# A change to a kernel

A Trainium2 kernel in raw Bass. Each change is traced through the code before it is run; then its result is given, and at the end why.

## The inputs

From the reference program:

~~~python
kernel_name = 'mk_conv_seq_d1_conv_nchw512_r2_c1aab3'
_drawn_inputs = setup_inputs
def setup_inputs(seed: int=0):
    np.random.seed(seed)
    _w = jnp.asarray
    def _rec_inputs():
        import jax
        import jax.numpy as jnp
        _gk = jax.random.key(seed)
        x = 7.22e-05 + 1 * jax.random.normal(jax.random.fold_in(_gk, 1), (4, 256, 32, 32), jnp.float32)
        return x
    x = _rec_inputs()
    def _L0_conv_setup():
        import jax, jax.numpy as jnp
        import numpy as np
        C = 256
        CQK = C // 8
        key = jax.random.key(seed)
        ks = jax.random.split(key, 7)
        s = 0.02
        x = jax.random.normal(ks[0], (4, C, 32, 32), dtype=jnp.float32)
        Wq = jax.random.normal(ks[1], (CQK, C), dtype=jnp.float32) * s
        bq = jnp.zeros((CQK,), dtype=jnp.float32)
        Wk = jax.random.normal(ks[2], (CQK, C), dtype=jnp.float32) * s
        bk = jnp.zeros((CQK,), dtype=jnp.float32)
        Wv = jax.random.normal(ks[3], (C, C), dtype=jnp.float32) * s
        bv = jnp.zeros((C,), dtype=jnp.float32)
        return {'x': x, 'Wq': Wq, 'bq': bq, 'Wk': Wk, 'bk': bk, 'Wv': Wv, 'bv': bv}
    _L0_conv_all = _L0_conv_setup()
    _L0_conv_in = {k: v for k, v in _L0_conv_all.items() if k in ('Wq', 'bq', 'Wk', 'bk', 'Wv', 'bv')}
    del _L0_conv_all
    return {'x': x, 'L0_conv_Wq': _L0_conv_in['Wq'], 'L0_conv_bq': _L0_conv_in['bq'], 'L0_conv_Wk': _L0_conv_in['Wk'], 'L0_conv_bk': _L0_conv_in['bk'], 'L0_conv_Wv': _L0_conv_in['Wv'], 'L0_conv_bv': _L0_conv_in['bv']}
def setup_inputs(seed=0):
    import zlib
    import numpy as np
    out = dict(_drawn_inputs(seed))
    spreads = {'L0_conv_bq': (0.0, 0.8), 'L0_conv_bk': (0.0, 0.8), 'L0_conv_bv': (0.0, 0.1)}
    factors = {'L0_conv_Wq': 4.268, 'L0_conv_Wk': 4.042, 'L0_conv_Wv': 3.241}
    for name, (base, spread) in spreads.items():
        noise = np.random.default_rng([zlib.crc32(name.encode()), seed]).standard_normal(out[name].shape)
        drawn = base * np.exp(spread * noise) if base else spread * noise
        out[name] = jnp.asarray(drawn.astype(out[name].dtype))
    for name, factor in factors.items():
        out[name] = (out[name] * factor).astype(out[name].dtype)
    return out
~~~

## The kernel

This version passes the check below.

~~~python
from contextlib import ExitStack
import concourse.bass as bass
from concourse import mybir
def nonlocal_attention(nc, x, wqk_t, bias_qk, wv_t, bv, out):
    fp32 = mybir.dt.float32
    fp32r = mybir.dt.float32r
    ALU = mybir.AluOpType
    ACT = mybir.ActivationFunctionType
    AX = mybir.AxisListType
    P = 128
    BATCH, C, N = x.shape
    CQK = C // 8
    CT = C // P
    HALF = N // 2
    JT = N // P
    TH = JT // 2
    VT = HALF // C
    PER = 2 * JT
    RING = 8
    AHEAD = 2
    SHIFT = 3 * CQK
    K_A = SHIFT
    K_B = SHIFT + 2
    DMA = 16
    LOAD_PRODUCTS = 8
    WAIT_PRODUCTS = 8
    HI, LO = 0, 1
    QUARTER = N // 4
    LOW, FIRST_LOW = 0, 1
    LOW_BLOCKS = {LOW: (1, 3), FIRST_LOW: (1, 2, 3)}
    CUT_BY_ACT = (0, 9, 11)
    SPLIT_BY_POOL = (0, 9, 11, 13)
    S, QK, V, ROW = "scores", "project q, k", "project v", "shifts to rows"
    FRONT = {0: (S, 6, 0), 1: (S, 7, 0), 2: (QK, 0, 1), 3: (QK, 1, 1),
             7: (S, 0, 1), 8: (S, 1, 1), 9: (S, 2, 1), 10: (S, 3, 1), 11: (V, 0, 1),
             12: (S, 4, 1), 14: (S, 5, 1), 15: (V, 1, 1)}
    SLOT = {item[:2]: n % 2 for n, item in enumerate(FRONT.values())}
    ROWS = {5: (ROW, 1, 0), 13: (ROW, 0, 1)}
    CUT_X = (5, 6, 7, 8)
    SPLIT_X = 12
    x_v = x.rearrange("b (t p) n -> b p t n", p=P)
    out_v = out.rearrange("b (t p) n -> b p t n", p=P)
    ctx = ExitStack()
    with ctx:
        def sb(name, shape, dt=fp32):
            return ctx.enter_context(nc.sbuf_tensor(name, shape, dt))
        def sem(name):
            return ctx.enter_context(nc.semaphore(name))
        x_sb = sb("x_sb", [P, BATCH, CT, N])
        x_hi = sb("x_hi", [P, 2, CT, N], fp32r)
        x_lo = sb("x_lo", [P, 2, CT, N], fp32r)
        wqk = sb("wqk", [P, CT, P])
        wqk_hi = sb("wqk_hi", [P, CT, P], fp32r)
        wqk_lo = sb("wqk_lo", [P, CT, P], fp32r)
        wqk_pair = sb("wqk_pair", [P, CT, P], fp32r)
        qk_rest = sb("qk_rest", [P, N])
        wv = sb("wv", [P, CT, C])
        wv_hi = sb("wv_hi", [P, CT, C], fp32r)
        wv_lo = sb("wv_lo", [P, CT, C], fp32r)
        bias = sb("bias", [P, 2])
        lo_rows = sb("lo_rows", [P, 2])
        lo_bias = sb("lo_bias", [P, 2])
        idle = sb("idle", [P, HALF], mybir.dt.bfloat16)
        bv_sb = sb("bv_sb", [P, CT])
        eye = sb("eye", [P, P])
        eye_r = sb("eye_r", [P, P], fp32r)
        ones = sb("ones", [P, N])
        qk_cut = sb("qk_cut", [P, N], fp32r)
        qk_parts = sb("qk_parts", [P, N], fp32r)
        q_a = sb("q_a", [P, N], fp32r)
        k_a = sb("k_a", [P, N], fp32r)
        q_b = sb("q_b", [P, N], fp32r)
        k_b = sb("k_b", [P, N], fp32r)
        v_hi = sb("v_hi", [P, JT, C], fp32r)
        v_lo = sb("v_lo", [P, JT, C], fp32r)
        dump = sb("dump", [P, 2, N])
        negmax = sb("negmax", [P, JT])
        rowsum = sb("rowsum", [P, JT])
        logsum = sb("logsum", [P, JT])
        shift = sb("shift", [P, JT])
        shift_parts = sb("shift_parts", [P, JT, 2], fp32r)
        w_full = sb("w_full", [P, RING, HALF])
        w_hi = sb("w_hi", [P, RING, HALF], fp32r)
        w_lo = sb("w_lo", [P, RING, HALF], fp32r)
        o_sb = sb("o_sb", [P, 2, CT, HALF])
        acc = ctx.enter_context(nc.psum_tensor("acc", [P, CT, HALF], fp32))
        st = ctx.enter_context(nc.psum_tensor("st", [P, 2, HALF], fp32))
        slot = [ctx.enter_context(nc.psum_tensor(f"slot{i}", [P, N], fp32)) for i in range(2)]
        x0_in = [sem(f"x0_in{i}") for i in range(4)]
        x1_in = sem("x1_in")
        x_in = sem("x_in")
        wqk_in = sem("wqk_in")
        wv_in = sem("wv_in")
        bias_in = sem("bias_in")
        bv_in = sem("bv_in")
        consts = sem("consts")
        eye_made = sem("eye_made")
        ones_put = sem("ones_put")
        wcut = sem("wcut")
        wsplit = sem("wsplit")
        pair_made = sem("pair_made")
        qk_rested = sem("qk_rested")
        wv_split = sem("wv_split")
        x0_cut = sem("x0_cut")
        x0_split = sem("x0_split")
        x1_cut = sem("x1_cut")
        x1_split = sem("x1_split")
        x_cut = sem("x_cut")
        x_split = sem("x_split")
        q_put = sem("q_put")
        q_hi_put = [sem("q_hi_put0"), sem("q_hi_put1")]
        k_lo_put = sem("k_lo_put")
        k_hi_put = sem("k_hi_put")
        qk_ready = sem("qk_ready")
        qk_cut_done = sem("qk_cut_done")
        qk_split = sem("qk_split")
        qa_in = [sem("qa_in0"), sem("qa_in1")]
        ka_in = [sem("ka_in0"), sem("ka_in1")]
        qb_in = [sem("qb_in0"), sem("qb_in1")]
        q_dup_in = [sem("q_dup_in0"), sem("q_dup_in1")]
        k_dup_in = [sem("k_dup_in0"), sem("k_dup_in1")]
        kb_in = [sem("kb_in0"), sem("kb_in1")]
        scores_ready = sem("scores_ready")
        negmax_ready = sem("negmax_ready")
        rowsum_ready = sem("rowsum_ready")
        logsum_ready = sem("logsum_ready")
        shift_full = sem("shift_full")
        shift_cut = sem("shift_cut")
        shift_ready = sem("shift_ready")
        row_ready = sem("row_ready")
        row_put = sem("row_put")
        v_ready = sem("v_ready")
        v_cut = sem("v_cut")
        v_split = sem("v_split")
        st_ready = sem("st_ready")
        exp_done = sem("exp_done")
        w_cut_act = sem("w_cut_act")
        w_cut_dve = sem("w_cut_dve")
        w_split_pool = sem("w_split_pool")
        w_split_dve = sem("w_split_dve")
        av_done = sem("av_done")
        acc0_ready = sem("acc0_ready")
        acc_read = sem("acc_read")
        out_sent = [sem("out_sent0"), sem("out_sent1")]
        PRE = RING
        def cols(h):
            return slice(h * HALF, (h + 1) * HALF)
        def front(s, more):
            what, k, image = (FRONT | ROWS).get(s, (None, 0, 0))
            return (what, k, image) if image == 0 or more else (None, 0, 0)
        def place(s, b):
            return b + s // PER, s % PER // JT, s % JT
        def quarter(i):
            return slice(i * QUARTER, (i + 1) * QUARTER)
        def flat(banks):
            return banks[:, :, :].rearrange("p i n -> p (i n)")
        FIRST_HOME = {0: flat(acc), 1: slot[0][:, :], 2: flat(st), 3: flat(acc), 4: slot[1][:, :], 5: slot[0][:, :]}
        def s_home(t, first):
            return FIRST_HOME[t] if first else slot[SLOT[S, t]][:, :]
        def v_home(i, first):
            if first:
                return (slot[1][:, cols(1)], slot[0][:, cols(0)], st[:, 1, :], acc[:, 0, :])[i]
            return slot[SLOT[V, i // 2]][:, cols(i % 2)]
        def made(mine, b, tile):
            return len(mine) * (b + tile // PER) + sum(j <= tile % PER for j in mine)
        def last_ring(mine):
            return sum(j >= PER - RING for j in mine)
        CUT_BY_DVE = [j for j in range(PER) if j not in CUT_BY_ACT]
        SPLIT_BY_DVE = [j for j in range(PER) if j not in SPLIT_BY_POOL]
        def wait_w_cut(engine, b, tile):
            if tile % PER in CUT_BY_ACT:
                engine.wait_ge(w_cut_act, made(CUT_BY_ACT, b, tile))
            else:
                engine.wait_ge(w_cut_dve, made(CUT_BY_DVE, b, tile))
        def wait_w_split(engine, b, tile):
            if tile % PER in SPLIT_BY_POOL:
                engine.wait_ge(w_split_pool, last_ring(SPLIT_BY_POOL) + made(SPLIT_BY_POOL, b, tile))
            else:
                engine.wait_ge(w_split_dve, last_ring(SPLIT_BY_DVE) + made(SPLIT_BY_DVE, b, tile))
        def blocks(engine, dst, row, src_row, h, done):
            engine.dma_start(dst[row * CQK:(row + 1) * CQK, cols(h)].bitcast(fp32),
                             qk_parts[src_row * CQK:(src_row + 1) * CQK, cols(h)].bitcast(fp32)).then_inc(done, DMA)
        block = ctx.enter_context(nc.Block())
        @block.sync
        def _(sp):
            for h in range(2):
                sp.sem_inc(out_sent[h], 1)
            sp.dma_start(wqk[:, :, :], wqk_t.rearrange("(t p) m -> p t m", p=P)).then_inc(wqk_in, DMA)
            for i in range(4):
                sp.dma_start(x_sb[:, 0, :, quarter(i)], x_v[0, :, :, quarter(i)]).then_inc(x0_in[i], DMA)
            sp.dma_start(wv[:, :, :], wv_t.rearrange("(t p) m -> p t m", p=P)).then_inc(wv_in, DMA)
            sp.dma_start(x_sb[:, 1, :, :], x_v[1]).then_inc(x1_in, DMA)
            def first_stacks(b):
                sp.wait_ge(scores_ready, JT * b)
                for h in range(2):
                    sp.wait_ge(kb_in[h], DMA * b)
                    sp.wait_ge(qb_in[h], DMA * b)
                for h in range(2):
                    sp.wait_ge(qk_cut_done, 2 * b + h + 1)
                    blocks(sp, k_a, 0, 1, h, ka_in[h])
                    blocks(sp, q_a, 0, 0, h, qa_in[h])
                    sp.wait_ge(qk_split, 2 * b + h - 1)
                    blocks(sp, k_a, 1, 3, h, ka_in[h])
                    blocks(sp, q_a, 2, 2, h, qa_in[h])
            def second_stack(dst, src, h, done):
                sp.dma_start(dst[0:SHIFT, cols(h)].bitcast(fp32), src[0:SHIFT, cols(h)].bitcast(fp32)).then_inc(done, DMA)
            for h in range(2):
                sp.wait_ge(k_lo_put, h + 1)
                sp.wait_ge(k_hi_put, h + 1)
                second_stack(k_b, k_a, h, kb_in[h])
                sp.wait_ge(q_put, h + 1)
                sp.wait_ge(q_hi_put[h], 1)
                second_stack(q_b, q_a, h, qb_in[h])
            for b in range(2, BATCH):
                sp.dma_start(x_sb[:, b, :, :], x_v[b]).then_inc(x_in, DMA)
                sp.wait_ge(x_in, DMA * (b - 1))
            def send(b, h):
                sp.wait_ge(acc_read, 2 * (2 * b + h) + 4)
                sp.dma_start(out_v[b, :, :, cols(h)], o_sb[:, h, :, :]).then_inc(out_sent[h], DMA)
            for b in range(BATCH - 1):
                first_stacks(b + 1)
                sp.wait_ge(st_ready, PER * b + JT)
                sp.wait_ge(qa_in[0], 2 * DMA * (b + 1))
                sp.wait_ge(q_dup_in[0], DMA * (b + 1))
                second_stack(q_b, q_a, 0, qb_in[0])
                send(b, 0)
                sp.wait_ge(st_ready, PER * b + JT + TH)
                sp.wait_ge(ka_in[0], 2 * DMA * (b + 1))
                sp.wait_ge(k_dup_in[0], DMA * (b + 1))
                second_stack(k_b, k_a, 0, kb_in[0])
                sp.wait_ge(st_ready, PER * b + PER)
                sp.wait_ge(ka_in[1], 2 * DMA * (b + 1))
                sp.wait_ge(k_dup_in[1], DMA * (b + 1))
                second_stack(k_b, k_a, 1, kb_in[1])
                sp.wait_ge(qa_in[1], 2 * DMA * (b + 1))
                sp.wait_ge(q_dup_in[1], DMA * (b + 1))
                second_stack(q_b, q_a, 1, qb_in[1])
                send(b, 1)
            send(BATCH - 1, 0)
            for c in range(CT):
                sp.wait_ge(acc_read, 4 * BATCH + 1 + c)
                sp.dma_start(out_v[BATCH - 1, :, c, cols(1)], o_sb[:, 1, c, :]).then_inc(out_sent[1], DMA)
            for h in range(2):
                sp.wait_ge(out_sent[h], DMA * (BATCH + h) + 1)
        @block.gpsimd
        def _(pool):
            if last_ring(SPLIT_BY_POOL):
                pool.sem_inc(w_split_pool, last_ring(SPLIT_BY_POOL))
            pool.dma_start(bias[:, :], bias_qk).then_inc(bias_in, DMA)
            nc.gpsimd.memset(eye[:, :], 0.0).then_inc(eye_made, 1)
            pool.wait_ge(eye_made, 1)
            nc.gpsimd.affine_select(out=eye[:, :], in_=eye[:, :], compare_op=ALU.not_equal, fill=1.0,
                                    base=0, pattern=[[-1, P]], channel_multiplier=1).then_inc(eye_made, 1)
            pool.wait_ge(wsplit, 1)
            for half, parts in enumerate((wqk_hi, wqk_lo)):
                nc.gpsimd.tensor_copy(
                    wqk_pair[:, :, half * 2 * CQK:(half + 1) * 2 * CQK].rearrange("p c (g r) -> p c g r", g=2),
                    parts[:, :, :].bitcast(fp32).rearrange("p c (g d r) -> p c g d r", g=2, d=2)[:, :, :, 0, :],
                ).then_inc(pair_made, 1)
            pool.wait_ge(wcut, 2)
            nc.gpsimd.tensor_tensor(wv_lo[:, :, :], wv[:, :, :], wv_hi[:, :, :].bitcast(fp32),
                                    ALU.subtract).then_inc(wv_split, 1)
            pool.dma_start(bv_sb[:, :], bv).then_inc(bv_in, DMA)
            def split_w(b, tile):
                if tile % PER not in SPLIT_BY_POOL:
                    return
                n, j = PER * b + tile, tile % JT
                pool.wait_ge(exp_done, n + 1)
                wait_w_cut(pool, b, tile)
                pool.wait_ge(av_done, n + 1)
                nc.gpsimd.tensor_tensor(w_lo[:, j % RING, :], w_full[:, j % RING, :],
                                        w_hi[:, j % RING, :].bitcast(fp32), ALU.subtract).then_inc(w_split_pool, 1)
            def prepare_x1(i):
                if i == 0:
                    pool.wait_ge(x1_in, DMA)
                nc.gpsimd.tensor_copy(x_hi[:, 1, :, quarter(i)], x_sb[:, 1, :, quarter(i)]).then_inc(x1_cut, 1)
                pool.wait_ge(x1_cut, i + 1)
                nc.gpsimd.tensor_tensor(x_lo[:, 1, :, quarter(i)], x_sb[:, 1, :, quarter(i)],
                                        x_hi[:, 1, :, quarter(i)].bitcast(fp32), ALU.subtract).then_inc(x1_split, 1)
            for i in range(3):
                prepare_x1(i)
            for j in range(AHEAD):
                split_w(0, j)
            prepare_x1(3)
            def second_blocks(b, h):
                pool.wait_ge(scores_ready, JT * b)
                pool.wait_ge(kb_in[h], DMA * b)
                pool.wait_ge(qb_in[h], DMA * b)
                pool.wait_ge(qk_cut_done, 2 * b + h + 1)
                blocks(pool, k_a, 2, 1, h, k_dup_in[h])
                blocks(pool, q_a, 1, 0, h, q_dup_in[h])
            for b in range(BATCH):
                for tile in range(AHEAD if b == 0 else 0, PER):
                    if tile == AHEAD and b + 1 < BATCH:
                        for h in range(2):
                            second_blocks(b + 1, h)
                    split_w(b, tile)
        @block.scalar
        def _(act):
            act.preload_act_table_set("natural_log_exp_and_others")
            act.wait_ge(consts, 2)
            nc.scalar.activation(k_b[SHIFT:K_B, :], ones[SHIFT:K_B, :], ACT.Copy).then_inc(ones_put, 1)
            act.wait_ge(wqk_in, DMA)
            nc.scalar.activation(wqk_hi[:, :, :], wqk[:, :, :], ACT.Copy).then_inc(wcut, 1)
            for i in range(4):
                act.wait_ge(x0_in[i], DMA)
                nc.scalar.activation(x_hi[:, 0, :, quarter(i)], x_sb[:, 0, :, quarter(i)], ACT.Copy).then_inc(x0_cut, 1)
            def cut_qk(b, h, low=LOW):
                act.wait_ge(qk_ready, 2 * b + h + 1)
                if b:
                    act.wait_ge(qb_in[h], DMA * b)
                    act.wait_ge(kb_in[h], DMA * b)
                    nc.scalar.activation(qk_parts[0:2 * CQK, cols(h)], slot[SLOT[QK, h]][0:2 * CQK, 0:HALF],
                                         ACT.Identity, bias=bias[0:2 * CQK, 1:2]).then_inc(qk_cut_done, 1)
                    return
                nc.scalar.activation(qk_cut[:, cols(h)], slot[SLOT[QK, h]][:, 0:HALF], ACT.Identity,
                                     bias=lo_bias[:, low:low + 1],
                                     scale=lo_rows[:, low:low + 1]).then_inc(qk_cut_done, 1)
            def sum_exp(b, t, first=False):
                act.wait_ge(negmax_ready, JT * b + t + 1)
                if first and t in (2, 3):
                    act.wait_ge(rowsum_ready, t - 1)
                nc.scalar.activation(dump[:, t % 2, :], s_home(t, first), ACT.Exp,
                                     bias=negmax[:, t:t + 1], accum_out=rowsum[:, t:t + 1]).then_inc(rowsum_ready, 1)
            def log_sums(b, h):
                act.wait_ge(rowsum_ready, JT * b + TH * h + TH)
                nc.scalar.activation(logsum[:, TH * h:TH * h + TH], rowsum[:, TH * h:TH * h + TH],
                                     ACT.Ln).then_inc(logsum_ready, 1)
            def put_rows(b, h):
                act.wait_ge(row_ready, 2 * b + h + 1)
                nc.scalar.activation(q_b[SHIFT:K_B, cols(h)], st[0:2, 0, :], ACT.Copy).then_inc(row_put, 1)
            def cut_v(b, i, first=False):
                act.wait_ge(v_ready, 4 * b + i + 1)
                if not first:
                    act.wait_ge(av_done, PRE + PER * (b - 1) + JT + VT * i + VT)
                nc.scalar.activation(v_hi[:, VT * i:VT * i + VT, :],
                                     v_home(i, first).rearrange("p (j c) -> p j c", c=C), ACT.Copy).then_inc(v_cut, 1)
            def exp(b, tile):
                n, j = PER * b + tile, tile % JT
                act.wait_ge(st_ready, n + 1)
                if tile % PER in CUT_BY_ACT:
                    act.wait_ge(av_done, n + 1)
                    nc.scalar.activation(w_hi[:, j % RING, :], st[:, j % 2, :], ACT.Exp).then_inc(w_cut_act, 1)
                wait_w_split(act, b, tile - RING)
                nc.scalar.activation(w_full[:, j % RING, :], st[:, j % 2, :], ACT.Exp).then_inc(exp_done, 1)
            def cut_x(b, i):
                if i == 0:
                    act.wait_ge(x_in, DMA * (b - 1))
                    act.wait_ge(v_ready, 4 * (b - 1))
                nc.scalar.activation(x_hi[:, b % 2, :, quarter(i)], x_sb[:, b, :, quarter(i)],
                                     ACT.Copy).then_inc(x_cut, 1)
            def put_k_hi(h):
                act.wait_ge(qk_cut_done, h + 1)
                nc.scalar.activation(k_a[0:2 * CQK, cols(h)], qk_cut[2 * CQK:4 * CQK, cols(h)].bitcast(fp32),
                                     ACT.Copy).then_inc(k_hi_put, 1)
            act.wait_ge(wsplit, 2)
            cut_qk(0, 0, FIRST_LOW)
            put_k_hi(0)
            cut_qk(0, 1, FIRST_LOW)
            act.wait_ge(q_put, 1)
            nc.scalar.activation(q_a[2 * CQK:3 * CQK, cols(0)], q_a[0:CQK, cols(0)].bitcast(fp32),
                                 ACT.Copy).then_inc(q_hi_put[0], 1)
            put_k_hi(1)
            act.wait_ge(wv_in, DMA)
            nc.scalar.activation(wv_hi[:, :, :], wv[:, :, :], ACT.Copy).then_inc(wcut, 1)
            act.wait_ge(eye_made, 2)
            nc.scalar.activation(eye_r[:, :], eye[:, :], ACT.Copy).then_inc(wcut, 1)
            for t in range(TH):
                sum_exp(0, t, True)
            log_sums(0, 0)
            cut_v(0, 0, True)
            cut_v(0, 1, True)
            put_rows(0, 0)
            cut_v(0, 2, True)
            cut_v(0, 3, True)
            exp(0, 0)
            sum_exp(0, TH, True)
            exp(0, 1)
            sum_exp(0, TH + 1, True)
            def turn(b, more):
                for s in range(PER):
                    if s + AHEAD < PER or more:
                        exp(b, s + AHEAD)
                    if s in CUT_X and b + 2 < BATCH:
                        cut_x(b + 2, CUT_X.index(s))
                    what, k, image = front(s, more)
                    if what == ROW:
                        put_rows(b + image, k)
                    what, t, image = front(s - 1, more)
                    if what == S:
                        sum_exp(b + image, t)
                        if t % TH == TH - 1:
                            log_sums(b + image, t // TH)
                    what, k, image = front(s, more)
                    if what == QK:
                        cut_qk(b + 1, k)
                    if what == V:
                        for i in (2 * k, 2 * k + 1):
                            cut_v(b + 1, i)
            for b in range(BATCH):
                turn(b, b + 1 < BATCH)
        @block.vector
        def _(dve):
            dve.sem_inc(w_split_dve, last_ring(SPLIT_BY_DVE))
            nc.vector.memset(idle[:, :], 0.0).then_inc(consts, 1)
            nc.vector.memset(ones[SHIFT:SHIFT + 32, :], 1.0).then_inc(consts, 1)
            for low, blocks in LOW_BLOCKS.items():
                for row in range(4):
                    nc.vector.memset(lo_rows[row * CQK:(row + 1) * CQK, low:low + 1],
                                     float(row in blocks)).then_inc(consts, 1)
            dve.wait_ge(wcut, 1)
            nc.vector.tensor_tensor(wqk_lo[:, :, :], wqk[:, :, :], wqk_hi[:, :, :].bitcast(fp32),
                                    ALU.subtract).then_inc(wsplit, 1)
            dve.wait_ge(bias_in, DMA)
            dve.wait_ge(consts, 10)
            nc.vector.tensor_scalar(lo_bias[:, :], lo_rows[:, :], bias[:, 0:1], None, ALU.mult).then_inc(wsplit, 1)
            for i in range(4):
                dve.wait_ge(x0_cut, i + 1)
                nc.vector.tensor_tensor(x_lo[:, 0, :, quarter(i)], x_sb[:, 0, :, quarter(i)],
                                        x_hi[:, 0, :, quarter(i)].bitcast(fp32), ALU.subtract).then_inc(x0_split, 1)
            def split_x(b, i):
                dve.wait_ge(x_cut, 4 * (b - 2) + i + 1)
                nc.vector.tensor_tensor(x_lo[:, b % 2, :, quarter(i)], x_sb[:, b, :, quarter(i)],
                                        x_hi[:, b % 2, :, quarter(i)].bitcast(fp32), ALU.subtract).then_inc(x_split, 1)
            def split_block(dst, h, rows):
                return nc.vector.scalar_tensor_tensor(
                    out=dst, in0=slot[SLOT[QK, h]][rows, 0:HALF], scalar=bias[rows, 0:1],
                    in1=qk_cut[rows, cols(h)].bitcast(fp32), op0=ALU.add, op1=ALU.subtract)
            def put_k_lo(h):
                dve.wait_ge(qk_cut_done, h + 1)
                split_block(k_a[2 * CQK:3 * CQK, cols(h)], h, slice(3 * CQK, 4 * CQK)).then_inc(k_lo_put, 1)
            def put_q(h):
                dve.wait_ge(qk_cut_done, h + 1)
                split_block(q_a[0:2 * CQK, cols(h)], h, slice(0, 2 * CQK)).then_inc(q_put, 1)
            def split_qk(b, h):
                dve.wait_ge(qk_cut_done, 2 * b + h + 1)
                nc.vector.scalar_tensor_tensor(
                    out=qk_rest[2 * CQK:P, cols(h)], in0=slot[SLOT[QK, h]][0:2 * CQK, 0:HALF],
                    scalar=bias[0:2 * CQK, 1:2], in1=qk_parts[0:2 * CQK, cols(h)].bitcast(fp32),
                    op0=ALU.add, op1=ALU.subtract).then_inc(qk_rested, 1)
            def add_rest(b, h):
                dve.wait_ge(qk_rested, 2 * b + h - 1)
                nc.vector.tensor_tensor(qk_parts[2 * CQK:P, cols(h)], slot[SLOT[QK, h]][2 * CQK:P, 0:HALF],
                                        qk_rest[2 * CQK:P, cols(h)], ALU.add).then_inc(qk_split, 1)
            def row_max(b, t, first=False):
                dve.wait_ge(scores_ready, JT * b + t + 1)
                nc.vector.tensor_reduce(out=negmax[:, t:t + 1], in_=s_home(t, first),
                                        op=ALU.max, axis=AX.X, negate=True).then_inc(negmax_ready, 1)
            def shifts(b, h):
                part = slice(TH * h, TH * h + TH)
                dve.wait_ge(logsum_ready, 2 * b + h + 1)
                nc.vector.tensor_tensor(shift[:, part], negmax[:, part], logsum[:, part],
                                        ALU.subtract).then_inc(shift_full, 1)
                dve.wait_ge(shift_full, 2 * b + h + 1)
                nc.vector.tensor_copy(shift_parts[:, part, HI], shift[:, part]).then_inc(shift_cut, 1)
                dve.wait_ge(shift_cut, 2 * b + h + 1)
                nc.vector.tensor_tensor(shift_parts[:, part, LO], shift[:, part],
                                        shift_parts[:, part, HI].bitcast(fp32), ALU.subtract).then_inc(shift_ready, 1)
            def split_v(b, i, first=False):
                dve.wait_ge(v_cut, 4 * b + i + 1)
                nc.vector.tensor_tensor(v_lo[:, VT * i:VT * i + VT, :],
                                        v_home(i, first).rearrange("p (j c) -> p j c", c=C),
                                        v_hi[:, VT * i:VT * i + VT, :].bitcast(fp32), ALU.subtract).then_inc(v_split, 1)
            def cut_w(b, tile):
                if tile % PER in CUT_BY_ACT:
                    return
                n, j = PER * b + tile, tile % JT
                dve.wait_ge(exp_done, n + 1)
                dve.wait_ge(av_done, n + 1)
                nc.vector.tensor_copy(w_hi[:, j % RING, :], w_full[:, j % RING, :]).then_inc(w_cut_dve, 1)
            def split_w(b, tile):
                if tile % PER in SPLIT_BY_POOL:
                    return
                n, j = PER * b + tile, tile % JT
                dve.wait_ge(exp_done, n + 1)
                wait_w_cut(dve, b, tile)
                dve.wait_ge(av_done, n + 1)
                nc.vector.tensor_tensor(w_lo[:, j % RING, :], w_full[:, j % RING, :],
                                        w_hi[:, j % RING, :].bitcast(fp32), ALU.subtract).then_inc(w_split_dve, 1)
            def finish(b, h, c):
                if c == 0:
                    dve.wait_ge(acc0_ready, 2 * b + h + 1)
                    dve.wait_ge(out_sent[h], DMA * b + 1)
                else:
                    dve.wait_ge(av_done, PRE + PER * b + JT * h + JT)
                nc.vector.scalar_tensor_tensor(out=o_sb[:, h, c, :], in0=acc[:, c, :], scalar=bv_sb[:, c:c + 1],
                                               in1=x_sb[:, b, c, cols(h)], op0=ALU.add, op1=ALU.add).then_inc(acc_read, 1)
            put_q(0)
            put_k_lo(0)
            put_k_lo(1)
            for t in range(TH):
                row_max(0, t, True)
            put_q(1)
            dve.wait_ge(q_put, 2)
            nc.vector.tensor_copy(q_a[2 * CQK:3 * CQK, cols(1)],
                                  q_a[0:CQK, cols(1)].bitcast(fp32)).then_inc(q_hi_put[1], 1)
            shifts(0, 0)
            for i in range(4):
                split_v(0, i, True)
                if i == 1:
                    row_max(0, TH, True)
            row_max(0, TH + 1, True)
            dve.wait_ge(bv_in, DMA)
            for j in range(AHEAD):
                cut_w(0, j)
                split_w(0, j)
            def turn(b, more):
                for s in range(PER):
                    what, k, image = front(s - 1, more)
                    before, t, its = front(s - 2, more)
                    summed = before == S and t % TH == TH - 1
                    if s == SPLIT_X and b + 2 < BATCH:
                        for i in range(4):
                            split_x(b + 2, i)
                    if summed:
                        shifts(b + its, t // TH)
                    ahead = s + AHEAD < PER or more
                    if s % JT == JT - 1:
                        for c in range(CT):
                            finish(b, s // JT, c)
                    if ahead:
                        cut_w(b, s + AHEAD)
                    if what == QK:
                        split_qk(b + 1, k)
                    if ahead:
                        split_w(b, s + AHEAD)
                    if what == QK:
                        add_rest(b + 1, k)
                    if what == V:
                        for i in (2 * k, 2 * k + 1):
                            split_v(b + 1, i)
                    what, k, image = front(s, more)
                    if what == S:
                        row_max(b + image, k)
                    if s == PER - 1 and more:
                        for i in (2, 3):
                            split_v(b + 1, i)
            for b in range(BATCH):
                turn(b, b + 1 < BATCH)
        @block.tensor
        def _(pe):
            pe.sem_inc(av_done, PRE)
            pe.sem_inc(acc_read, 2)
            def group(dst, terms):
                for i, (lhs, rhs) in enumerate(terms):
                    last = nc.tensor.matmul(dst, lhs, rhs, start=(i == 0), stop=(i == len(terms) - 1))
                return last
            def project_qk(b, h):
                if b == 1:
                    pe.wait_ge(x1_split, 2 * h + 2)
                else:
                    pe.wait_ge(x_split, 4 * (b - 2) + 2 * h + 2)
                pe.wait_ge(rowsum_ready, JT * b - 1 + h)
                pe.wait_ge(pair_made, 2)
                home = slot[SLOT[QK, h]]
                def both_halves(c):
                    return nc.tensor.matmul(home[:, 0:HALF], wqk_pair[:, c, :], x_hi[:, b % 2, c, cols(h)],
                                            start=(c == 0), stop=(c == CT - 1))
                both_halves(0)
                for c in range(CT):
                    nc.tensor.matmul(home[0:2 * CQK, 0:HALF], wqk_pair[:, c, 0:2 * CQK],
                                     x_lo[:, b % 2, c, cols(h)], start=False, stop=False)
                both_halves(CT - 1).then_inc(qk_ready, 1)
            def first_project_qk(i):
                x = quarter(i)
                dst = slot[SLOT[QK, i // 2]][:, i % 2 * QUARTER:(i % 2 + 1) * QUARTER]
                if i == 0:
                    pe.wait_ge(wcut, 1)
                pe.wait_ge(x0_cut, i + 1)
                for c in range(CT):
                    nc.tensor.matmul(dst, wqk_hi[:, c, :], x_hi[:, 0, c, x], start=(c == 0), stop=False)
                if i == 0:
                    pe.wait_ge(wsplit, 1)
                for c in range(CT):
                    nc.tensor.matmul(dst, wqk_lo[:, c, :], x_hi[:, 0, c, x], start=False, stop=False)
                pe.wait_ge(x0_split, i + 1)
                for c in range(CT):
                    last = nc.tensor.matmul(dst, wqk_hi[:, c, :], x_lo[:, 0, c, x], start=False, stop=(c == CT - 1))
                if i % 2 == 1:
                    last.then_inc(qk_ready, 1)
            def scores(b, t):
                if t == 0:
                    pe.wait_ge(qa_in[0], 2 * DMA * b)
                    pe.wait_ge(ka_in[0], 2 * DMA * b)
                    pe.wait_ge(ka_in[1], 2 * DMA * b)
                    pe.wait_ge(q_dup_in[0], DMA * b)
                    pe.wait_ge(k_dup_in[0], DMA * b)
                    pe.wait_ge(k_dup_in[1], DMA * b)
                elif t in (2, 3):
                    pe.wait_ge(rowsum_ready, JT * b + t - 1)
                elif t in (4, 6):
                    pe.wait_ge(rowsum_ready, JT * b + t)
                if t == TH:
                    pe.wait_ge(qa_in[1], 2 * DMA * b)
                    pe.wait_ge(q_dup_in[1], DMA * b)
                if t in (5, 7):
                    pe.wait_ge(v_split, 4 * b + t - 3)
                for h in range(2):
                    last = nc.tensor.matmul(s_home(t, False)[:, cols(h)], q_a[0:K_A, t * P:(t + 1) * P],
                                            k_a[0:K_A, cols(h)], start=True, stop=True)
                last.then_inc(scores_ready, 1)
            def first_scores(t):
                for h in range(2):
                    if t == 0:
                        pe.wait_ge(k_lo_put, h + 1)
                        pe.wait_ge(k_hi_put, h + 1)
                    if t == 0 and h == 0:
                        pe.wait_ge(q_put, 1)
                        pe.wait_ge(q_hi_put[0], 1)
                    if t == 3 and h == 0:
                        pe.wait_ge(rowsum_ready, 1)
                    if t == 4 and h == 0:
                        pe.wait_ge(q_put, 2)
                        pe.wait_ge(q_hi_put[1], 1)
                    if t in (4, 5) and h == 0:
                        pe.wait_ge(v_split, t - 3)
                    last = nc.tensor.matmul(s_home(t, True)[:, cols(h)], q_a[0:K_A, t * P:(t + 1) * P],
                                            k_a[0:K_A, cols(h)], start=True, stop=True)
                last.then_inc(scores_ready, 1)
            def v_tile(b, t, first=False):
                px = slice(t * P, (t + 1) * P)
                terms = [(xs[:, b % 2, c, px], w[:, c, :]) for c in range(CT)
                         for xs, w in ((x_hi, wv_hi), (x_hi, wv_lo), (x_lo, wv_hi))]
                last = group(v_home(t // VT, first)[:, t % VT * C:(t % VT + 1) * C], terms)
                if t % VT == VT - 1:
                    last.then_inc(v_ready, 1)
            def project_v(b, g):
                pe.wait_ge(rowsum_ready, JT * b + 3 + 2 * g)
                for jj in range(TH):
                    v_tile(b, TH * g + jj)
            def rows(b, h, first=False):
                pe.wait_ge(shift_ready, 2 * b + h + 1)
                if first:
                    pe.wait_ge(wcut, 3)
                    pe.wait_ge(ones_put, 1)
                    pe.wait_ge(rowsum_ready, 3)
                else:
                    pe.wait_ge(exp_done, PER * b + JT * h - 1)
                for t in range(TH):
                    last = nc.tensor.matmul(st[0:2, 0, t * P:(t + 1) * P], shift_parts[:, TH * h + t, :],
                                            eye_r[:, :], start=True, stop=True)
                last.then_inc(row_ready, 1)
            def scores_t(b, h, j):
                if j == 0:
                    pe.wait_ge(row_put, 2 * b + h + 1)
                    pe.wait_ge(qb_in[h], DMA * (b + 1))
                    if h == 0:
                        pe.wait_ge(kb_in[0], DMA * (b + 1))
                if j == TH and h == 0:
                    pe.wait_ge(kb_in[1], DMA * (b + 1))
                nc.tensor.matmul(st[:, j % 2, :], k_b[0:K_B, j * P:(j + 1) * P], q_b[0:K_B, cols(h)],
                                 start=True, stop=True).then_inc(st_ready, 1)
            def weigh_v(b, h, j):
                n = PER * b + JT * h + j
                r = j % RING
                if h == 0 and j in (0, TH):
                    pe.wait_ge(v_split, 4 * b + 2 + j // VT)
                wait_w_cut(pe, b, JT * h + j)
                for c in range(CT):
                    ch = slice(c * P, (c + 1) * P)
                    if j == 0:
                        pe.wait_ge(acc_read, 2 * (2 * b + h) + c + 1)
                    for v in (v_hi, v_lo):
                        nc.tensor.matmul(acc[:, c, :], v[:, j, ch], w_hi[:, r, :],
                                         start=(j == 0 and v is v_hi), stop=False)
                    if j == JT - 1 and c == 0:
                        wait_w_split(pe, b, JT * h + j)
                        nc.tensor.matmul(acc[:, c, :], v_hi[:, j, ch], w_lo[:, r, :],
                                         start=False, stop=True).then_inc(acc0_ready, 1)
                wait_w_split(pe, b, JT * h + j)
                for c in range(1 if j == JT - 1 else 0, CT):
                    last = nc.tensor.matmul(acc[:, c, :], v_hi[:, j, c * P:(c + 1) * P], w_lo[:, r, :],
                                            start=False, stop=(j == JT - 1))
                last.then_inc(av_done, 1)
            def keep_busy(count):
                for i in range(count):
                    nc.tensor.matmul(st[:, 0, :], idle[:, 0:P], idle[:, :], start=True, stop=True)
            pe.wait_ge(consts, 1)
            keep_busy(LOAD_PRODUCTS)
            for i in range(4):
                first_project_qk(i)
            keep_busy(WAIT_PRODUCTS)
            for t in range(3):
                first_scores(t)
            pe.wait_ge(wv_split, 1)
            for t in range(2):
                v_tile(0, t, True)
            first_scores(3)
            pe.wait_ge(rowsum_ready, 2)
            for t in range(2, 4):
                v_tile(0, t, True)
            pe.wait_ge(rowsum_ready, 3)
            for t in range(4, 6):
                v_tile(0, t, True)
            pe.wait_ge(rowsum_ready, 4)
            v_tile(0, 6, True)
            rows(0, 0, True)
            first_scores(TH)
            v_tile(0, 7, True)
            scores_t(0, 0, 0)
            first_scores(TH + 1)
            pe.wait_ge(v_split, 3)
            scores_t(0, 0, 1)
            pe.wait_ge(v_split, 4)
            def turn(b, more):
                for s in range(PER):
                    if s + AHEAD < PER or more:
                        pe.wait_ge(exp_done, PER * b + s + AHEAD - 1)
                        scores_t(*place(s + AHEAD, b))
                    what, k, image = front(s, more)
                    if what == ROW:
                        rows(b + image, k)
                    weigh_v(b, s // JT, s % JT)
                    if what == S:
                        scores(b + image, k)
                    elif what == QK:
                        project_qk(b + 1, k)
                    elif what == V:
                        project_v(b + 1, k)
            for b in range(BATCH):
                turn(b, b + 1 < BATCH)
_OUT = (4, 256, 32, 32)
def kernel(x, L0_conv_Wq, L0_conv_bq, L0_conv_Wk, L0_conv_bk, L0_conv_Wv, L0_conv_bv):
    import numpy as np
    import concourse.bacc as bacc
    from concourse.bass_utils import run_bass_kernel_spmd
    x, wq, bq, wk, bk, wv, bv = (np.asarray(a) for a in (
        x, L0_conv_Wq, L0_conv_bq, L0_conv_Wk, L0_conv_bk, L0_conv_Wv, L0_conv_bv))
    images, channels = x.shape[:2]
    arrays = {
        "x": np.ascontiguousarray(x.reshape(images, channels, -1)),
        "wqk_t": np.ascontiguousarray(np.concatenate([wq, wq, wk, wk], axis=0).T),
        "bias_qk": np.ascontiguousarray(np.stack([np.concatenate([bq, bq, bk, bk]),
                                                  np.concatenate([bq, bk, bq, bk])], axis=1)),
        "wv_t": np.ascontiguousarray(wv.T),
        "bv": np.ascontiguousarray(bv.reshape(-1, 128).T),
    }
    nc = bacc.Bacc("TRN2", target_bir_lowering=False, num_devices=1)
    args = [nc.dram_tensor(n, a.shape, mybir.dt.from_np(a.dtype), kind="ExternalInput").ap() for n, a in arrays.items()]
    out = nc.dram_tensor("out", arrays["x"].shape, mybir.dt.float32, kind="ExternalOutput").ap()
    nonlocal_attention(nc, *args, out)
    r = run_bass_kernel_spmd(nc, [arrays], core_ids=[0])
    return r.results[0]["out"].reshape(x.shape)
~~~

## The check

Each version is built for the chip and then run in the instruction-level simulator with its race detector on. The run must end, and the outputs must be finite and agree with the reference within bounds. A version can fail by a data race, a semaphore race, a deadlock, NaN or inf, wrong values, a read of memory that it has not written, or a refusal by the build. The simulator fills memory that was never written with NaN and refuses most reads of bytes that still belong to an earlier tile.

## Change 1, to the kernel above

~~~diff
--- before.py
+++ after.py
@@ -17,6 +17,7 @@
     VT = HALF // C
     PER = 2 * JT
     RING = 8
+    TILES = BATCH * PER
     AHEAD = 2
     SHIFT = 3 * CQK
     K_A = SHIFT
@@ -141,6 +142,9 @@
         av_done = sem("av_done")
         acc0_ready = sem("acc0_ready")
         acc_read = sem("acc_read")
+        tail_ready = sem("tail_ready")
+        tail_read = sem("tail_read")
+        tail_sent = sem("tail_sent")
         out_sent = [sem("out_sent0"), sem("out_sent1")]
         PRE = RING
         def cols(h):
@@ -237,11 +241,13 @@
                 second_stack(q_b, q_a, 1, qb_in[1])
                 send(b, 1)
             send(BATCH - 1, 0)
-            for c in range(CT):
-                sp.wait_ge(acc_read, 4 * BATCH + 1 + c)
-                sp.dma_start(out_v[BATCH - 1, :, c, cols(1)], o_sb[:, 1, c, :]).then_inc(out_sent[1], DMA)
+            sp.wait_ge(acc_read, 4 * BATCH + 1)
+            sp.dma_start(out_v[BATCH - 1, :, 0, cols(1)], o_sb[:, 1, 0, :]).then_inc(out_sent[1], DMA)
+            sp.wait_ge(tail_read, 1)
+            sp.dma_start(out_v[BATCH - 1, :, CT - 1, quarter(2)], o_sb[:, 1, CT - 1, 0:QUARTER]).then_inc(tail_sent, DMA)
             for h in range(2):
-                sp.wait_ge(out_sent[h], DMA * (BATCH + h) + 1)
+                sp.wait_ge(out_sent[h], DMA * BATCH + 1)
+            sp.wait_ge(tail_sent, 2 * DMA)
         @block.gpsimd
         def _(pool):
             if last_ring(SPLIT_BY_POOL):
@@ -399,6 +405,9 @@
                             cut_v(b + 1, i)
             for b in range(BATCH):
                 turn(b, b + 1 < BATCH)
+            act.wait_ge(tail_read, 2)
+            act.dma_start(out_v[BATCH - 1, :, CT - 1, quarter(3)],
+                          o_sb[:, 1, CT - 1, QUARTER:HALF]).then_inc(tail_sent, DMA)
         @block.vector
         def _(dve):
             dve.sem_inc(w_split_dve, last_ring(SPLIT_BY_DVE))
@@ -485,6 +494,12 @@
                     dve.wait_ge(av_done, PRE + PER * b + JT * h + JT)
                 nc.vector.scalar_tensor_tensor(out=o_sb[:, h, c, :], in0=acc[:, c, :], scalar=bv_sb[:, c:c + 1],
                                                in1=x_sb[:, b, c, cols(h)], op0=ALU.add, op1=ALU.add).then_inc(acc_read, 1)
+            def finish_tail(i):
+                dve.wait_ge(tail_ready, i + 1)
+                part = quarter(i)
+                nc.vector.scalar_tensor_tensor(
+                    out=o_sb[:, 1, CT - 1, part], in0=acc[:, CT - 1, part], scalar=bv_sb[:, CT - 1:CT],
+                    in1=x_sb[:, BATCH - 1, CT - 1, quarter(2 + i)], op0=ALU.add, op1=ALU.add).then_inc(tail_read, 1)
             put_q(0)
             put_k_lo(0)
             put_k_lo(1)
@@ -516,8 +531,11 @@
                         shifts(b + its, t // TH)
                     ahead = s + AHEAD < PER or more
                     if s % JT == JT - 1:
-                        for c in range(CT):
+                        for c in range(CT if more or s < PER - 1 else CT - 1):
                             finish(b, s // JT, c)
+                        if not more and s == PER - 1:
+                            for i in range(2):
+                                finish_tail(i)
                     if ahead:
                         cut_w(b, s + AHEAD)
                     if what == QK:
@@ -656,7 +674,8 @@
                 if h == 0 and j in (0, TH):
                     pe.wait_ge(v_split, 4 * b + 2 + j // VT)
                 wait_w_cut(pe, b, JT * h + j)
-                for c in range(CT):
+                last_tile = n == TILES - 1
+                for c in range(CT - 1 if last_tile else CT):
                     ch = slice(c * P, (c + 1) * P)
                     if j == 0:
                         pe.wait_ge(acc_read, 2 * (2 * b + h) + c + 1)
@@ -667,6 +686,16 @@
                         wait_w_split(pe, b, JT * h + j)
                         nc.tensor.matmul(acc[:, c, :], v_hi[:, j, ch], w_lo[:, r, :],
                                          start=False, stop=True).then_inc(acc0_ready, 1)
+                if last_tile:
+                    ch = slice((CT - 1) * P, CT * P)
+                    for i in range(2):
+                        part = quarter(i)
+                        for v, w in ((v_hi, w_hi), (v_lo, w_hi), (v_hi, w_lo)):
+                            last = nc.tensor.matmul(acc[:, CT - 1, part], v[:, j, ch], w[:, r, part],
+                                                    start=False, stop=(w is w_lo),
+                                                    skip_group_check=(i == 1))
+                        last.then_inc(tail_ready, 1)
+                    return
                 wait_w_split(pe, b, JT * h + j)
                 for c in range(1 if j == JT - 1 else 0, CT):
                     last = nc.tensor.matmul(acc[:, c, :], v_hi[:, j, c * P:(c + 1) * P], w_lo[:, r, :],
~~~

### Trace

**Step 1. The hunks.**
- `TILES = BATCH * PER`: a new constant. With N = 1024, JT = 8, PER = 16 and BATCH = 4, it is 64.
- Three semaphores: `tail_ready`, `tail_read`, `tail_sent`.
- sync: the last image's second half is sent as channel block 0, then columns `quarter(2)` of block 1. The final waits become `DMA * BATCH + 1` for both `out_sent`, plus `tail_sent` at 32.
- scalar: a DMA of `quarter(3)` of block 1 after its last turn.
- vector: `finish_tail(i)` reads `acc[:, 1, quarter(i)]` and writes `o_sb[:, 1, 1, quarter(i)]`. The last turn calls `finish` for c = 0 only, then `finish_tail` twice.
- tensor: on n = 63 the c loop covers c = 0 only. Block 1 then runs as two column halves of three matmuls each, with `tail_ready` on each half, and returns.

**Step 2. Counts on `acc_read` and `out_sent`.** `acc_read` starts at 2 and gains 4 per image. After three images and the first half of the last it is 2 + 12 + 2 = 16, and `finish(3, 1, 0)` makes it 17. The sync wait `4 * BATCH + 1` = 17 is met exactly there. `send(3, 0)` waits for 2·6 + 4 = 16, which is met. `out_sent[0]` is 1 + 4·16 = 65. `out_sent[1]` is 1 + 3·16 from the earlier images plus 16 from the block 0 DMA, also 65. Both final waits ask for 65, so they close.

**Step 3. Does dropping `av_done` on tile 63 strand a wait?** The new path returns before `last.then_inc(av_done, 1)`, so `av_done` ends at 8 + 63 = 71. The largest `n + 1` wait on it is 64. `finish(3, 1, 1)`, which would have needed 8 + 48 + 8 + 8 = 72, is no longer called: `range(CT if more or s < PER - 1 else CT - 1)` gives only c = 0 at s = 15 of the last image. At s = 7 of that image both channel blocks run, with a wait at 64, reached after tile 55. No wait is stranded.

**Step 4. `tail_sent`: two DMAs, one count.** Sync and scalar each add 16 from different queues. The only wait is for 32, which needs both in full, so no partial count can satisfy it. The Trainium skill's page "DMA: Bandwidth & Descriptors" warns that an intermediate value does not say which transfer has landed, and no intermediate value is awaited. `tail_read` is raised only by vector: sync waits for 1 before sending columns 0:256 of `o_sb[:, 1, 1]`, and scalar waits for 2 before sending 256:512. Those match `quarter(2)` and `quarter(3)` of the output. `tail_ready` comes from the tensor engine alone, once per half, in order.

**Step 5. Overwriting `o_sb[:, 1, 1]`.** `finish_tail` has no `out_sent` wait of its own. Vector ran `finish(3, 1, 0)` just before it, whose `dve.wait_ge(out_sent[h], DMA * b + 1)` is 49: image 2's second half has been sent whole. That closes it. `bv_sb` was awaited at the start, and x columns 512:768 and 768:1024 are the original half cut in two, so the operands and values agree.

**Step 6. Inputs of the six tail matmuls.** For tile 15, `wait_w_cut` was called at the top. It is not in `CUT_BY_ACT` or `SPLIT_BY_POOL`, so vector cuts and splits it. The c = 0 branch with j = 7 calls `wait_w_split` before the tail code, so `w_lo[:, 7, :]` is ready. No tail matmul has `start`, and block 1's bank was started at j = 0 of this half, so every column has its written bit set and accumulates. The three products per half equal the original three.

**Step 7. The group flags.** Half 0 sets `stop=True` on columns 0:256 although the group was opened over 512. Half 1 then adds without a start, under `skip_group_check`. The Trainium skill says on the PSUM page that `last_mm` has no observable effect, so the sums are right. How the builder treats a stop on part of a group is not printed; the flag is placed where such a check would object.

**Step 8. Who touches block 1's bank at once?** `acc` is [128, 2, 512] fp32, so each `acc[:, c, :]` is 2048 bytes, exactly one bank. Both halves of block 1 lie in the same bank over all 128 partitions. The tensor engine runs:
- three matmuls into columns 0:256, the last with `then_inc(tail_ready, 1)`, giving 1;
- three matmuls into columns 256:512, giving 2.

Between these there is no wait. Vector does `dve.wait_ge(tail_ready, 1)` for i = 0 and reads `acc[:, 1, 0:256]`. Is anything ordering that read against the second three writes? `tail_ready` ≥ 1 covers only the first three. The tensor engine waits on neither `tail_read` nor anything else in half 1. The columns are disjoint, but the bank and all four quadrants are shared. The same page states that a TensorE write and a VectorE read on one bank and quadrant collide whether or not their bytes overlap, with no arbitration, and that guarding must be by bank, not address.

**Step 9. Could timing or another edge save it?** Vector first runs `finish(3, 1, 0)` over 512 columns, starting at `acc0_ready`, while the tensor engine runs six 256-column products. By the page's rates, each takes roughly 0.65 µs, so the read may begin near the end of half 1's writes. That is no order, only a near tie. Elsewhere in the printed code the tested handovers are by whole banks: `acc0_ready` is raised after bank 0's last product while writes go on in bank 1, `qk_ready` is raised only after both quarters of a bank, and `v_ready` after two 256-column tiles. Half 1's own read waits for 2 and is ordered.

**Step 10. Weighing.** Counts, operands, accumulation and DMA ordering all close. What remains is the first `finish_tail` reading a PSUM bank into which the second half's matmuls are still free to write. A detector that goes by order and by bank should report this as a bank conflict; one that needs real overlap in simulated time or overlapping bytes might let it through. The forecast is a data race in PSUM, with a pass as the main alternative.

Verdict before the run: it fails with a data race (chance of passing: 30 in 100).

### Result

The version failed with a data race.

~~~text
PsumBankConflict: PSUM bank conflict (core 0): DVE READ(acc) and the earlier PE WRITE(acc) both use PSUM bank 1, partitions 0-31, and nothing orders them: the earlier instruction is PE instruction #803 and engine DVE is only synchronized with PE instructions through #800.
Prior Instruction I-2524 :  PE Matmult out=[dt.float32@acc_set+768:[[1024, 128], [1, 256]]] in=[dt.float32r@w_lo_set+3840:[[4096, 128], [1, 256]], dt.float32r@v_hi_set+1920:[[2048, 128], [1, 128]]] start_tensor_calc=False stop_tensor_calc=True tile_size=(128, 128) tile_position=(0, 0)  update:S[tail_ready]++1
Current Instruction I-1356 : DVE TensorScalarPtr wait:S[tail_ready]>=1 out=[dt.float32@o_sb_set+1536:[[2048, 128], [1, 256]]] in=[dt.float32@acc_set+512:[[1024, 128], [1, 256]], dt.float32@bv_sb_set+1:[[2, 128], [1, 1]], dt.float32@x_sb_set+7680:[[8192, 128], [1, 256]]] op0=AluOpType.add reverse0=False op1=AluOpType.add reverse1=False apply_transpose=False is_tensor_scalar_addr=False is_scalar_tensor_tensor=True is_tensor_tensor_scan=False negate_second_output=False  update:S[tail_read]++1
~~~

## Trying a fix

Step 8 found this: PE #803 is the last product at `acc_set+768`, raising `tail_ready` to 2. DVE reads `acc_set+512` after `tail_ready>=1`, synchronized only through #800. Both reads must follow all six products; waiting for 2 in `finish_tail` supplies that and keeps the split reads and sends.

~~~diff
--- before.py
+++ after.py
@@ -496,5 +496,5 @@
                                                in1=x_sb[:, b, c, cols(h)], op0=ALU.add, op1=ALU.add).then_inc(acc_read, 1)
             def finish_tail(i):
-                dve.wait_ge(tail_ready, i + 1)
+                dve.wait_ge(tail_ready, 2)
                 part = quarter(i)
                 nc.vector.scalar_tensor_tensor(
~~~

With `tail_ready` at 2, every write to block 1's bank is ordered before either vector read, and the tensor engine writes that bank no more. The tensor engine waits on nothing from the tail, so no deadlock is added, and the count reaches exactly 2. The counts on `tail_read` and `tail_sent` stay. The remaining risk is a fault hidden behind this one, in the stop on part of a group or in the two-queue sends. Chance of passing: 91 in 100.

The patched version passed the check.

The run confirms that waiting for `tail_ready` 2 removes the conflict, and the check finds no second fault behind it; the patched version was not run on a chip. The patch cures the fault. It gives up the overlap of the first half's read with the second half's products. "Both reads must follow all six products" is too strong: a tensor-engine wait for `tail_read` 1 before the second half would also order the bank, though untried.

## Why change 1 failed

The PSUM skill page gives the rule, and the detector reports by it: guard by bank × quadrant, not by address. Before the change, block 1's read waited for `av_done`, raised after the last write to its bank.

A chip can be harmed: the page reports `PSUM_COLLISION`, status 1004 and mostly wrong data for the colliding reader when the accesses overlap in time. That these two would overlap was not run.

The trace in hindsight. Step 8 decided it. Step 1 is false in "The last turn calls `finish` for c = 0 only": with s = 7 it calls c = 0 and c = 1, and c = 0 alone at s = 15; step 3 has this right. The doubt in step 10, whether a checker needs overlap in time or in bytes, is settled: it reports by bank and by order. The build's silence on the partial `stop`, which the patched version keeps, closes step 7's doubt as far as the build. Step 9's times are estimates that no run measured.

To carry over. When a change splits a matmul's columns so that one part can be drained while the next is computed, check that the parts lie in different PSUM banks, or that semaphores order the read against every write to the shared bank: the reader waits for the last write, or the writes that come after wait for the reader.
